# A change to a kernel

A Trainium2 kernel in Tile for eight cores. Each change is traced through the code before it is run; then its result is given, and at the end why.

## The inputs

From the reference program:

~~~python
kernel_name = 'mk_flamingo_gated_d1_seqx_r4_92b591'
~~~

The reference program's inputs, by name, type and shape, before any split over the cores:

~~~text
x: bfloat16 [8, 100, 1024]
ctx_4096: bfloat16 [8, 361, 1024]
g_xattn: bfloat16 [1]
g_ffn: bfloat16 [1]
L0_ffn_W_gate: bfloat16 [1024, 8]
L0_ffn_b_gate: bfloat16 [8]
L0_ffn_W_e: bfloat16 [8, 1024, 1024]
L0_ffn_b_e: bfloat16 [8, 1024]
~~~

## The kernel

This version passes the check below.

~~~python
from concourse import bass, mybir
from concourse.libnrt import get_dma_mask_from_physical, logical_to_physical_core_id, PhysicalAddress
from concourse.kernels.custom_comms.operand import DstId, remote_transfer
BF = mybir.dt.bfloat16
F32 = mybir.dt.float32
ALU = mybir.AluOpType
ACT = mybir.ActivationFunctionType
AX = mybir.AxisListType
ALL = ("core_a", "core_b", "hbm")
NT = 100
NK = 361
D = 1024
NE = 8
C = 64
KC = D // 128
KT = ((0, 128), (128, 128), (256, 105))
EPS = 1e-5
HH = D // 2
QS = ((0, 256), (256, 256))
EORD = (0, 2, 4, 6, 1, 3, 5, 7)
def input_shard_spec():
    return {
        "x": (ALL, None, None),
        "ctx_4096": (ALL, None, None),
        "L0_ffn_W_e": (None, None, "hbm"),
        "L0_ffn_b_e": (None, "hbm"),
    }
def _bits(mask, n, skip=0):
    e = [i for i in range(16) if mask >> i & 1][skip:skip + n]
    assert len(e) == n
    return sum(1 << i for i in e)
class Peers:
    def __init__(self, arm):
        self.rank = arm.logical % NE
        base = arm.logical - self.rank
        self.me = arm.pa
        self.pa = []
        for r in range(NE):
            ph = logical_to_physical_core_id(base + r, arm.pa.node_id, trn_type="TRN2")
            self.pa.append(PhysicalAddress.from_phys(ph))
        assert self.pa[self.rank].phys == arm.pa.phys, (self.pa[self.rank].phys, arm.pa.phys)
    def mask(self, r):
        return get_dma_mask_from_physical(self.me.phys, self.pa[r].phys)
    def id(self, r):
        return DstId(rid=self.pa[r].rid, pnc=self.pa[r].pnc)
def kernel(tc, ins, outs):
    nc = tc.nc
    x, ctx = ins["x"], ins["ctx_4096"]
    Wg, bg = ins["L0_ffn_W_gate"], ins["L0_ffn_b_gate"]
    We, be = ins["L0_ffn_W_e"], ins["L0_ffn_b_e"]
    gx, gf = ins["g_xattn"], ins["g_ffn"]
    out = outs[0]
    with (
        tc.sbuf_pool(name="sb", bufs=1) as sb,
        tc.psum_pool(name="ps", bufs=1) as ps,
    ):
        def T(shape, dt, name):
            return sb.tile(shape, dt, name=name)
        def pm(name="m"):
            return ps.tile([128, 512], F32, tag="m", bufs=6, name=name)
        def pt(shape, name="t", dt=BF):
            return ps.tile(shape, dt, tag="t", bufs=2, name=name)
        xn_m = T([NT, D], BF, "xn_m")
        pk_m = T([NT, 2, NE], BF, "pk_m")
        x1h = T([NT, 2, HH], F32, "x1h")
        og = [T([NT, 4, 2, 2, w], BF, f"og{q}") for q, (o, w) in enumerate(QS)]
        with tc.collective(
            replica_groups=[list(range(NE))],
            shared_outs=[xn_m[:], pk_m[:], x1h[:]] + [g[:] for g in og], sems=3 + 2 * len(QS),
        ) as cc:
            s_xn, s_pk, s_x1 = cc.sems[0:3]
            s_g = [cc.sems[3 + 2 * q:5 + 2 * q] for q in range(len(QS))]
            x_sb = T([NT, D], BF, "x_sb")
            ctx_sb = T([128, 3, D + 18], BF, "ctx_sb")
            w_sb = T([128, NE, KC, HH], BF, "w_sb")
            wg_sb = T([128, KC, 9], BF, "wg_sb")
            b_sb = T([128, NE, HH], BF, "b_sb")
            be_sb = T([NE, HH], BF, "be_sb")
            sm = T([128, 16], BF, "sm")
            ones = T([128, 512], BF, "ones")
            nc.vector.memset(ones[:], 1.0)
            nc.vector.memset(wg_sb[:, :, 8:9], 1.0)
            nc.scalar.dma_start(out=x_sb[:], in_=x[0])
            for t, (o, n) in enumerate(KT):
                nc.sync.dma_start(out=ctx_sb[:n, t, 0:D], in_=ctx[0, o:o + n, :])
            nc.scalar.dma_start(out=wg_sb[:, :, 0:8], in_=Wg[:, :].rearrange("(p k) e -> p k e", k=KC))
            nc.scalar.dma_start(out=sm[:, 0:1], in_=gx[:].unsqueeze(0).broadcast_to([128, 1]))
            nc.scalar.dma_start(out=sm[:, 1:2], in_=gf[:].unsqueeze(0).broadcast_to([128, 1]))
            nc.scalar.dma_start(out=sm[:, 8:16], in_=bg[:].unsqueeze(0).broadcast_to([128, NE]))
            for q, (o, w) in enumerate(QS):
                for e in EORD:
                    nc.sync.dma_start(
                        out=w_sb[:, e, :, o:o + w], in_=We[e, :, o:o + w].rearrange("(p k) h -> p k h", k=KC)
                    )
                if q == 0:
                    nc.sync.dma_start(out=b_sb[:], in_=be[:, :].unsqueeze(0).broadcast_to([128, NE, HH]))
                    nc.sync.dma_start(out=be_sb[:], in_=be[:, :])
            wt = T([128, 1], F32, "wt")
            nc.scalar.activation(wt[:], ones[:, 0:1], ACT.Exp)
            def warm(n):
                m = pm("warm")
                for _ in range(n):
                    nc.tensor.matmul(m[:], ones[:, 0:128], ones[:], start=True, stop=True)
            warm(8)
            ident = T([128, 128], BF, "ident")
            upper = T([128, 128], BF, "upper")
            iot = T([NT, NE, C], BF, "iot")
            nc.gpsimd.affine_select(ident[:], ones[:, 0:128], pattern=[[1, 128]], compare_op=ALU.is_equal, fill=0.0, base=0, channel_multiplier=-1)
            nc.gpsimd.affine_select(upper[:], ones[:, 0:128], pattern=[[1, 128]], compare_op=ALU.is_gt, fill=0.0, base=0, channel_multiplier=-1)
            nc.gpsimd.iota(iot[:], pattern=[[0, NE], [1, C]], base=-128, channel_multiplier=0, allow_small_or_imprecise_dtypes=True)
            tieb = T([NT, NE], F32, "tieb")
            nc.gpsimd.iota(tieb[:], pattern=[[1, NE]], base=0, channel_multiplier=0, allow_small_or_imprecise_dtypes=True)
            identf = T([128, 128], F32, "identf")
            nc.gpsimd.tensor_copy(identf[:], ident[:])
            nmx = T([NT, 128], F32, "nmx")
            nc.gpsimd.memset(nmx[:], 0.0)
            xT = T([128, KC, 128], BF, "xT")
            nc.gpsimd.memset(xT[:, :, NT:128], 1.0)
            mhalf = T([128, 1], F32, "mhalf")
            nc.gpsimd.memset(mhalf[:], -0.5)
            def rstd(var, name):
                r = T([NT, 1], F32, name)
                v = T([NT, 1], F32, name + "v")
                nc.gpsimd.tensor_scalar(v[:], var, EPS, None, op0=ALU.add)
                nc.gpsimd.tensor_tensor(r[:], v[:], mhalf[:NT], op=ALU.pow)
                return r
            ctxT = T([128, KC, 384], BF, "ctxT")
            def ctx_T(t):
                o, n = KT[t]
                cv = ctx_sb[:n, t, 0:D].rearrange("q (p k) -> q k p", k=KC)
                tp = pt([128, KC, 128], "cTp")
                for k in range(KC):
                    nc.tensor.transpose(tp[:, k, 0:n], cv[:, k], ident[:n, :n])
                nc.scalar.copy(ctxT[:, 0:4, o:o + n], tp[:, 0:4, 0:n])
                nc.vector.tensor_copy(ctxT[:, 4:8, o:o + n], tp[:, 4:8, 0:n])
            xv = x_sb[:].rearrange("q (p k) -> q k p", k=KC)
            tpx = pt([128, KC, NT], "xTp")
            for k in range(KC):
                nc.tensor.transpose(tpx[:, k], xv[:, k], ident[:NT, :NT])
            nc.vector.tensor_copy(xT[:, 0:4, 0:NT], tpx[:, 0:4])
            nc.scalar.copy(xT[:, 4:8, 0:NT], tpx[:, 4:8])
            ctx_T(0)
            ctx_T(1)
            ctx_T(2)
            nc.gpsimd.tensor_copy(ctxT[:, :, NK:NK + NE], wg_sb[:, :, 0:8])
            st = T([NT, 2, 6], F32, "st")
            for h in range(2):
                nc.vector.bn_stats(st[:, h], x_sb[:, 512 * h:512 * h + 512])
            mv = T([NT, 2], F32, "mv")
            nc.vector.bn_aggr(mv[:], st[:])
            nc.vector.tensor_scalar(nmx[:, NT:NT + 1], mv[:, 0:1], -1.0, None, op0=ALU.mult)
            rs = rstd(mv[:, 1:2], "rs")
            A = pm("A")
            NS = NK + NE
            for k in range(KC):
                nc.tensor.matmul(A[:, 0:NS], xT[:, k], ctxT[:, k, 0:NS], start=(k == 0), stop=(k == KC - 1))
            tpm = pt([128, NT], "tpm", F32)
            nc.tensor.transpose(tpm[:], nmx[:], identf[:NT, :NT])
            nmT = T([128, NT], F32, "nmT")
            nc.vector.tensor_copy(nmT[:], tpm[:])
            S_sb = T([128, NS], F32, "S_sb")
            nc.scalar.copy(S_sb[:, 0:NK], A[:, 0:NK])
            xw = T([NT, NE], F32, "xw")
            nc.vector.tensor_copy(xw[:], A[:NT, NK:NS])
            nc.tensor.matmul(A[:NT, 0:NK], nmT[:], S_sb[:, 0:NK], start=False, stop=True, skip_group_check=True)
            G = pm("G")
            for t, (o, n) in enumerate(KT):
                for k in range(KC):
                    nc.tensor.matmul(G[:n, 12 * t:12 * t + 9], ctxT[:, k, o:o + n], wg_sb[:, k], start=(k == 0), stop=(k == KC - 1))
            for k in range(KC):
                nc.tensor.matmul(G[:NT, 40:48], ones[:, :NT], wg_sb[:, k, 0:8], start=(k == 0), stop=(k == KC - 1))
            mx = T([NT, 1], F32, "mx")
            nc.vector.reduce_max(mx[:], A[:NT, 0:NK], axis=AX.X)
            nb = T([NT, 1], F32, "nb")
            nc.vector.scalar_tensor_tensor(nb[:], mx[:], -1.0, rs[:], op0=ALU.mult, op1=ALU.mult)
            P = T([NT, NK], BF, "P")
            Z = T([NT, 1], F32, "Z")
            nc.scalar.activation(P[:], A[:NT, 0:NK], ACT.Exp, bias=nb[:], scale=rs[:], accum_out=Z[:])
            th = T([128, 2], F32, "th")
            nc.scalar.activation(th[:], sm[:, 0:2], ACT.Tanh)
            t2h = T([128, 1], F32, "t2h")
            bb = T([NT, NE], F32, "bb")
            for t, (o, n) in enumerate(KT):
                nc.vector.tensor_copy(ctx_sb[:n, t, D:D + 9], G[:n, 12 * t:12 * t + 9])
                nc.vector.tensor_tensor(ctx_sb[:n, t, D + 9:D + 18], G[:n, 12 * t:12 * t + 9], ctx_sb[:n, t, D:D + 9], op=ALU.subtract)
            sw = T([NT, NE], F32, "sw")
            nc.vector.tensor_copy(sw[:], G[:NT, 40:48])
            nc.vector.scalar_tensor_tensor(bb[:], tieb[:], -1e-6, sm[:NT, 8:16], op0=ALU.mult, op1=ALU.add)
            nc.vector.tensor_scalar(t2h[:], th[:, 1:2], 0.5, None, op0=ALU.mult)
            PT = T([128, 3, NT], BF, "PT")
            tp = pt([128, 3, NT], "PTp")
            for t, (o, n) in enumerate(KT):
                nc.tensor.transpose(tp[:n, t], P[:, o:o + n], ident[:NT, :NT])
            nc.vector.tensor_copy(PT[:, 0:2], tp[:, 0:2])
            nc.vector.tensor_copy(PT[:KT[2][1], 2], tp[:KT[2][1], 2])
            tz = T([NT, 1], F32, "tz")
            nc.vector.reciprocal(tz[:], Z[:])
            nc.vector.tensor_tensor(tz[:], tz[:], th[:NT, 0:1], op=ALU.mult)
            x1 = T([NT, D], F32, "x1")
            sq = T([NT, D], BF, "sq")
            cps = [pm("c0"), pm("c1")]
            L = pm("L")
            for t, (o, n) in enumerate(KT):
                for v in range(2):
                    nc.tensor.matmul(L[:NT, 0:9], PT[:n, t], ctx_sb[:n, t, D + 9 * v:D + 9 * v + 9], start=(t == 0 and v == 0), stop=(t == 2 and v == 1))
            for h in range(2):
                for t, (o, n) in enumerate(KT):
                    nc.tensor.matmul(cps[h][:NT], PT[:n, t], ctx_sb[:n, t, 512 * h:512 * h + 512], start=(t == 0), stop=(t == 2))
            tzd = T([NT, 1], F32, "tzd")
            nc.vector.tensor_scalar(tzd[:], tz[:], 1.0 / D, None, op0=ALU.mult)
            m2 = T([NT, 1], F32, "m2")
            nc.vector.scalar_tensor_tensor(m2[:], L[:NT, 8:9], tzd[:], mv[:, 0:1], op0=ALU.mult, op1=ALU.add)
            nm32 = T([NT, 1], F32, "nm32")
            nc.vector.tensor_scalar(nm32[:], m2[:], -1.0 / 32, None, op0=ALU.mult)
            vs = T([NT, 2], F32, "vs")
            for h in range(2):
                hs = slice(512 * h, 512 * h + 512)
                nc.vector.scalar_tensor_tensor(x1[:, hs], cps[h][:NT], tz[:], x_sb[:, hs], op0=ALU.mult, op1=ALU.add)
                nc.scalar.activation(sq[:, hs], x1[:, hs], ACT.Square, bias=nm32[:], scale=1.0 / 32, accum_out=vs[:, h:h + 1])
            u = T([NT, NE], F32, "u")
            nc.vector.scalar_tensor_tensor(u[:], L[:NT, 0:8], tz[:], xw[:], op0=ALU.mult, op1=ALU.add)
            nm2 = T([NT, 1], F32, "nm2")
            nc.vector.tensor_scalar(nm2[:], m2[:], -1.0, None, op0=ALU.mult)
            u2 = T([NT, NE], F32, "u2")
            nc.vector.scalar_tensor_tensor(u2[:], sw[:], nm2[:], u[:], op0=ALU.mult, op1=ALU.add)
            var2 = T([NT, 1], F32, "var2")
            nc.vector.tensor_tensor(var2[:], vs[:, 0:1], vs[:, 1:2], op=ALU.add)
            rs2 = rstd(var2[:], "rs2")
            nmr = T([NT, 1], F32, "nmr")
            nc.vector.tensor_tensor(nmr[:], nm2[:], rs2[:], op=ALU.mult)
            xn = T([NT, D], BF, "xn")
            for h in range(2):
                hs = slice(512 * h, 512 * h + 512)
                nc.scalar.activation(xn[:, hs], x1[:, hs], ACT.Identity, bias=nmr[:], scale=rs2[:])
            lg = T([NT, NE], F32, "lg")
            nc.vector.scalar_tensor_tensor(lg[:], u2[:], rs2[:], bb[:], op0=ALU.mult, op1=ALU.add)
            t8 = T([NT, NE], F32, "t8")
            nc.vector.max(t8[:], lg[:])
            pk = T([NT, 2, NE], BF, "pk")
            msk = pk[:, 1]
            nc.vector.tensor_scalar(msk, lg[:], t8[:, 1:2], None, op0=ALU.is_ge)
            nc.tensor.matmul(L[:NT, 16:24], upper[:NT, :NT], msk, start=True, stop=True)
            pos = T([NT, NE], BF, "pos")
            nc.vector.scalar_tensor_tensor(pos[:], msk, -128.0, L[:NT, 16:24], op0=ALU.mult, op1=ALU.add)
            sel = [T([NT, NE, C], BF, "sel_o"), T([NT, NE, C], BF, "sel_m")]
            nc.vector.tensor_tensor(sel[0][:], iot[:], pos[:].unsqueeze(2).broadcast_to([NT, NE, C]), op=ALU.is_equal)
            pv = pk[:, 0].rearrange("q (j r) -> q j r", r=2)
            pov = pos[:].rearrange("q (j r) -> q j r", r=2)
            for r in range(2):
                nc.gpsimd.tensor_copy(pv[:, :, 1 - r], pov[:, :, r])
            for arm in tc.SwitchCoreId([mybir.EngineType.Pool], n=512):
                p = Peers(arm)
                mate, hb = p.rank ^ 1, p.rank % 2
                lo8, hi8 = _bits(p.mask(mate), 8), _bits(p.mask(mate), 8, 8)
                def snd(sem, trs):
                    cc.remote_dma_fused([
                        remote_transfer(dst_ids=[p.id(r)], dma_engine_mask=m, remote_sem=sem.sem, src=s, dst=d)
                        for r, m, s, d in trs
                    ])
                snd(s_xn, [(mate, lo8 | hi8, xn[:], xn_m[:])])
                snd(s_pk, [(mate, lo8 | hi8, pk[:], pk_m[:])])
                snd(s_x1, [
                    (p.rank, lo8, x1[:, HH * hb:HH * hb + HH], x1h[:, 0]),
                    (mate, hi8, x1[:, HH * (1 - hb):HH * (1 - hb) + HH], x1h[:, 1]),
                ])
            xs = T([128, NE, KC, 128], BF, "xs")
            selT = T([128, 2, 4, NT], BF, "selT")
            mT = T([NE, 2, NT], BF, "mT")
            def compact(b, g):
                src = (xn, xn_m)[b]
                v = src[:].rearrange("q (p k) -> q k p", k=KC)
                si = g if b == 0 else 1 - g
                off = 64 * si
                sv = sel[b][:].rearrange("q (j r) c -> q r j c", r=2)[:, si]
                xv_ = xs[:].rearrange("p (j r) k c -> p r k j c", r=2)[:, g]
                for kp in range(KC // 2):
                    m = pm("xsp")
                    for kk in range(2):
                        nc.tensor.matmul(m[:, 256 * kk:256 * kk + 256], v[:, 2 * kp + kk], sv, start=True, stop=True)
                    d = xv_[:, 2 * kp:2 * kp + 2, :, off:off + 64]
                    s = m[:].rearrange("p (k j c) -> p k j c", k=2, j=4)
                    if kp % 2:
                        nc.vector.tensor_copy(d, s)
                    else:
                        nc.scalar.copy(d, s)
            def sel_T(b):
                tp = pt([128, 5, NT], "selTp")
                sv = sel[b][:].rearrange("q (j r) c -> q j (r c)", r=2)
                for j in range(4):
                    nc.tensor.transpose(tp[:, j], sv[:, j], ident[:NT, :NT])
                nc.tensor.transpose(tp[:NE, 4], msk if b == 0 else pk_m[:, 1], ident[:NT, :NT])
                nc.any.tensor_copy(selT[:, b], tp[:, 0:4])
                nc.any.tensor_copy(mT[:, b], tp[:NE, 4])
            compact(0, 0)
            compact(0, 1)
            sel_T(0)
            cc.wait_inc(s_pk, 16, acquire=[pk_m[:]])
            cc.wait_inc(s_xn, 16, acquire=[xn_m[:]])
            nc.vector.tensor_tensor(sel[1][:], iot[:], pk_m[:, 0].unsqueeze(2).broadcast_to([NT, NE, C]), op=ALU.is_equal)
            compact(1, 0)
            compact(1, 1)
            sel_T(1)
            cc.wait_inc(s_x1, 16, acquire=[x1h[:]])
            z = T([128, 2, 4, HH], BF, "z")
            osb = [T([NT, 2, w], BF, f"osb{q}") for q, (o, w) in enumerate(QS)]
            def ffn(q, e):
                o, w = QS[q]
                m = pm("y")
                for k in range(KC):
                    nc.tensor.matmul(m[:, 0:w], xs[:, e, k], w_sb[:, e, k, o:o + w], start=(k == 0), stop=(k == KC - 1))
                for i in range(2):
                    b = i if e % 2 == 0 else 1 - i
                    r = slice(64 * i, 64 * i + 64)
                    nc.vector.scalar_tensor_tensor(
                        z[r, b, e // 2, o:o + w], b_sb[r, e, o:o + w], -1.0, m[r, 0:w], op0=ALU.mult, op1=ALU.max
                    )
            def combine(q):
                o, w = QS[q]
                for b in range(2):
                    m = pm("o")
                    nc.tensor.matmul(m[:NT, 0:w], mT[:, b], be_sb[:, o:o + w], start=True, stop=False)
                    for j in range(4):
                        nc.tensor.matmul(m[:NT, 0:w], selT[:, b, j], z[:, b, j, o:o + w], start=False, stop=(j == 3))
                    nc.vector.scalar_tensor_tensor(
                        osb[q][:, b], m[:NT, 0:w], t2h[:NT], x1h[:, b, o:o + w], op0=ALU.mult, op1=ALU.add
                    )
            for q in range(len(QS)):
                for e in EORD:
                    ffn(q, e)
                combine(q)
            for arm in tc.SwitchCoreId([mybir.EngineType.Pool, mybir.EngineType.SP], n=512):
                p = Peers(arm)
                hb, s4 = p.rank % 2, p.rank // 2
                m0 = p.mask(0)
                nb_ = bin(m0).count("1") // 2
                for q in range(len(QS)):
                    cc.remote_dma_fused([
                        remote_transfer(dst_ids=[p.id(0)], dma_engine_mask=_bits(m0, nb_, nb_ * b),
                                        remote_sem=s_g[q][p.rank // 4].sem, src=osb[q][:, b],
                                        dst=og[q][:, s4, b ^ hb, hb])
                        for b in range(2)
                    ])
                if p.rank == 0:
                    for q, (o, w) in enumerate(QS):
                        for dd, inc in ((0, 4 * 16), (1, 4 * 8)):
                            cc.wait_inc(s_g[q][dd], inc, acquire=[og[q][:, 2 * dd:2 * dd + 2]])
                            for hb_ in range(2):
                                nc.sync.dma_start(
                                    out=out[4 * dd:4 * dd + 4, :, HH * hb_ + o:HH * hb_ + o + w].rearrange("b q h -> q b h"),
                                    in_=og[q][:, 2 * dd:2 * dd + 2, :, hb_].rearrange("q s b h -> q (s b) h"),
                                )
~~~

## The check

Each version is built for the chip and then run in the instruction-level simulator with its race detector on. The run must end, and the outputs must be finite and agree with the reference within bounds. A version can fail by a data race, a semaphore race, a deadlock, NaN or inf, wrong values, a read of memory that it has not written, or a refusal by the build. The simulator fills memory that was never written with NaN and refuses most reads of bytes that still belong to an earlier tile. Tile gives a tile its slot at its first write; tiles of one tag take their slots in the order in which the code first writes them, while other ready work may be reordered; a deadlock over slots is found when the kernel is built.

## Change 1, to the kernel above

~~~diff
--- before.py
+++ after.py
@@ -18,6 +18,7 @@
 HH = D // 2
 QS = ((0, 256), (256, 256))
 EORD = (0, 2, 4, 6, 1, 3, 5, 7)
+EARLY = 6
 def input_shard_spec():
     return {
         "x": (ALL, None, None),
@@ -57,9 +58,9 @@
         def T(shape, dt, name):
             return sb.tile(shape, dt, name=name)
         def pm(name="m"):
-            return ps.tile([128, 512], F32, tag="m", bufs=6, name=name)
+            return ps.tile([128, 512], F32, tag="m", bufs=5, name=name)
         def pt(shape, name="t", dt=BF):
-            return ps.tile(shape, dt, tag="t", bufs=2, name=name)
+            return ps.tile(shape, dt, tag="t", bufs=3, name=name)
         xn_m = T([NT, D], BF, "xn_m")
         pk_m = T([NT, 2, NE], BF, "pk_m")
         x1h = T([NT, 2, HH], F32, "x1h")
@@ -70,210 +71,230 @@
         ) as cc:
             s_xn, s_pk, s_x1 = cc.sems[0:3]
             s_g = [cc.sems[3 + 2 * q:5 + 2 * q] for q in range(len(QS))]
-            x_sb = T([NT, D], BF, "x_sb")
-            ctx_sb = T([128, 3, D + 18], BF, "ctx_sb")
-            w_sb = T([128, NE, KC, HH], BF, "w_sb")
-            wg_sb = T([128, KC, 9], BF, "wg_sb")
-            b_sb = T([128, NE, HH], BF, "b_sb")
-            be_sb = T([NE, HH], BF, "be_sb")
-            sm = T([128, 16], BF, "sm")
-            ones = T([128, 512], BF, "ones")
-            nc.vector.memset(ones[:], 1.0)
-            nc.vector.memset(wg_sb[:, :, 8:9], 1.0)
-            nc.scalar.dma_start(out=x_sb[:], in_=x[0])
-            for t, (o, n) in enumerate(KT):
-                nc.sync.dma_start(out=ctx_sb[:n, t, 0:D], in_=ctx[0, o:o + n, :])
-            nc.scalar.dma_start(out=wg_sb[:, :, 0:8], in_=Wg[:, :].rearrange("(p k) e -> p k e", k=KC))
-            nc.scalar.dma_start(out=sm[:, 0:1], in_=gx[:].unsqueeze(0).broadcast_to([128, 1]))
-            nc.scalar.dma_start(out=sm[:, 1:2], in_=gf[:].unsqueeze(0).broadcast_to([128, 1]))
-            nc.scalar.dma_start(out=sm[:, 8:16], in_=bg[:].unsqueeze(0).broadcast_to([128, NE]))
-            for q, (o, w) in enumerate(QS):
-                for e in EORD:
+            with tc.manual_schedule(engines={mybir.EngineType.PE, mybir.EngineType.Activation, mybir.EngineType.DVE, mybir.EngineType.SP}):
+                x_sb = T([NT, D], BF, "x_sb")
+                ctx_sb = T([128, 3, D + 18], BF, "ctx_sb")
+                w_sb = T([128, NE, KC, HH], BF, "w_sb")
+                wg_sb = T([128, KC, 9], BF, "wg_sb")
+                b_sb = T([128, NE, HH], BF, "b_sb")
+                be_sb = T([NE, HH], BF, "be_sb")
+                sm = T([128, 16], BF, "sm")
+                gate = T([1, 16], BF, "gate")
+                ones = T([128, 512], BF, "ones")
+                pk = T([NT, 2, NE], BF, "pk")
+                wt = T([128, 1], F32, "wt")
+                nc.vector.memset(wt[:], 0.0)
+                nc.vector.memset(ones[:], 1.0)
+                nc.vector.memset(wg_sb[:, :, 8:9], 1.0)
+                nc.scalar.activation(wt[:], wt[:], ACT.Exp)
+                nc.sync.dma_start(out=ctx_sb[:, 0, 0:D], in_=ctx[0, 0:128, :])
+                nc.scalar.dma_start(out=x_sb[:], in_=x[0])
+                for t, (o, n) in enumerate(KT):
+                    if t:
+                        nc.sync.dma_start(out=ctx_sb[:n, t, 0:D], in_=ctx[0, o:o + n, :])
+                nc.sync.dma_start(out=wg_sb[:, :, 0:8], in_=Wg[:, :].rearrange("(p k) e -> p k e", k=KC))
+                nc.sync.dma_start(out=sm[:, 0:1], in_=gx[:].unsqueeze(0).broadcast_to([128, 1]))
+                nc.sync.dma_start(out=sm[:, 1:2], in_=gf[:].unsqueeze(0).broadcast_to([128, 1]))
+                nc.sync.dma_start(out=sm[:, 8:16], in_=bg[:].unsqueeze(0).broadcast_to([128, NE]))
+                def load_w(q, e):
+                    o, w = QS[q]
                     nc.sync.dma_start(
                         out=w_sb[:, e, :, o:o + w], in_=We[e, :, o:o + w].rearrange("(p k) h -> p k h", k=KC)
                     )
-                if q == 0:
-                    nc.sync.dma_start(out=b_sb[:], in_=be[:, :].unsqueeze(0).broadcast_to([128, NE, HH]))
-                    nc.sync.dma_start(out=be_sb[:], in_=be[:, :])
-            wt = T([128, 1], F32, "wt")
-            nc.scalar.activation(wt[:], ones[:, 0:1], ACT.Exp)
-            def warm(n):
-                m = pm("warm")
-                for _ in range(n):
-                    nc.tensor.matmul(m[:], ones[:, 0:128], ones[:], start=True, stop=True)
-            warm(8)
-            ident = T([128, 128], BF, "ident")
-            upper = T([128, 128], BF, "upper")
-            iot = T([NT, NE, C], BF, "iot")
-            nc.gpsimd.affine_select(ident[:], ones[:, 0:128], pattern=[[1, 128]], compare_op=ALU.is_equal, fill=0.0, base=0, channel_multiplier=-1)
-            nc.gpsimd.affine_select(upper[:], ones[:, 0:128], pattern=[[1, 128]], compare_op=ALU.is_gt, fill=0.0, base=0, channel_multiplier=-1)
-            nc.gpsimd.iota(iot[:], pattern=[[0, NE], [1, C]], base=-128, channel_multiplier=0, allow_small_or_imprecise_dtypes=True)
-            tieb = T([NT, NE], F32, "tieb")
-            nc.gpsimd.iota(tieb[:], pattern=[[1, NE]], base=0, channel_multiplier=0, allow_small_or_imprecise_dtypes=True)
-            identf = T([128, 128], F32, "identf")
-            nc.gpsimd.tensor_copy(identf[:], ident[:])
-            nmx = T([NT, 128], F32, "nmx")
-            nc.gpsimd.memset(nmx[:], 0.0)
-            xT = T([128, KC, 128], BF, "xT")
-            nc.gpsimd.memset(xT[:, :, NT:128], 1.0)
-            mhalf = T([128, 1], F32, "mhalf")
-            nc.gpsimd.memset(mhalf[:], -0.5)
-            def rstd(var, name):
-                r = T([NT, 1], F32, name)
-                v = T([NT, 1], F32, name + "v")
-                nc.gpsimd.tensor_scalar(v[:], var, EPS, None, op0=ALU.add)
-                nc.gpsimd.tensor_tensor(r[:], v[:], mhalf[:NT], op=ALU.pow)
-                return r
-            ctxT = T([128, KC, 384], BF, "ctxT")
-            def ctx_T(t):
-                o, n = KT[t]
-                cv = ctx_sb[:n, t, 0:D].rearrange("q (p k) -> q k p", k=KC)
-                tp = pt([128, KC, 128], "cTp")
+                for e in EORD[:EARLY]:
+                    load_w(0, e)
+                nc.sync.dma_start(out=gate[:], in_=pk[0:1, :, :].rearrange("q a e -> q (a e)"))
+                nc.sync.dma_start(out=b_sb[:], in_=be[:, :].unsqueeze(0).broadcast_to([128, NE, HH]))
+                nc.sync.dma_start(out=be_sb[:], in_=be[:, :])
+                for e in EORD[EARLY:]:
+                    load_w(0, e)
+                for q in range(1, len(QS)):
+                    for e in EORD:
+                        load_w(q, e)
+                def warm(n):
+                    m = pm("warm")
+                    for _ in range(n):
+                        nc.tensor.matmul(m[:], ones[:, 0:128], ones[:], start=True, stop=True)
+                ident = T([128, 128], BF, "ident")
+                upper = T([128, 128], BF, "upper")
+                iot = T([NT, NE, C], BF, "iot")
+                nc.gpsimd.affine_select(ident[:], ones[:, 0:128], pattern=[[1, 128]], compare_op=ALU.is_equal, fill=0.0, base=0, channel_multiplier=-1)
+                nc.gpsimd.affine_select(upper[:], ones[:, 0:128], pattern=[[1, 128]], compare_op=ALU.is_gt, fill=0.0, base=0, channel_multiplier=-1)
+                mhalf = T([128, 1], F32, "mhalf")
+                nc.gpsimd.memset(mhalf[:], -0.5)
+                nc.gpsimd.iota(iot[:], pattern=[[0, NE], [1, C]], base=-128, channel_multiplier=0, allow_small_or_imprecise_dtypes=True)
+                tieb = T([NT, NE], F32, "tieb")
+                nc.gpsimd.iota(tieb[:], pattern=[[1, NE]], base=0, channel_multiplier=0, allow_small_or_imprecise_dtypes=True)
+                ctxT = T([128, KC, 384], BF, "ctxT")
+                nc.gpsimd.tensor_copy(ctxT[:, :, NK:NK + NE], wg_sb[:, :, 0:8])
+                def rstd(var, name):
+                    r = T([NT, 1], F32, name)
+                    v = T([NT, 1], F32, name + "v")
+                    nc.gpsimd.tensor_scalar(v[:], var, EPS, None, op0=ALU.add)
+                    nc.gpsimd.tensor_tensor(r[:], v[:], mhalf[:NT], op=ALU.pow)
+                    return r
+                xT = T([128, KC, NT], BF, "xT")
+                NS = NK + NE
+                A, S = pm("A"), pm("S")
+                def ctx_T(t):
+                    o, n = KT[t]
+                    cv = ctx_sb[:n, t, 0:D].rearrange("q (p k) -> q k p", k=KC)
+                    tp = pt([128, KC, 128], "cTp")
+                    for k in range(KC):
+                        nc.tensor.transpose(tp[:, k, 0:n], cv[:, k], ident[:n, :n])
+                    nc.scalar.copy(ctxT[:, 0:3, o:o + n], tp[:, 0:3, 0:n])
+                    nc.vector.tensor_copy(ctxT[:, 3:8, o:o + n], tp[:, 3:8, 0:n])
+                def row_sums(t):
+                    o, n = KT[t]
+                    for k in range(KC):
+                        nc.tensor.matmul(S[:NT, o:o + n], ones[:, :NT], ctxT[:, k, o:o + n], start=(k == 0), stop=(k == KC - 1))
+                warm(6)
+                ctx_T(0)
+                xv = x_sb[:].rearrange("q (p k) -> q k p", k=KC)
+                tpx = pt([128, KC, NT], "xTp")
                 for k in range(KC):
-                    nc.tensor.transpose(tp[:, k, 0:n], cv[:, k], ident[:n, :n])
-                nc.scalar.copy(ctxT[:, 0:4, o:o + n], tp[:, 0:4, 0:n])
-                nc.vector.tensor_copy(ctxT[:, 4:8, o:o + n], tp[:, 4:8, 0:n])
-            xv = x_sb[:].rearrange("q (p k) -> q k p", k=KC)
-            tpx = pt([128, KC, NT], "xTp")
-            for k in range(KC):
-                nc.tensor.transpose(tpx[:, k], xv[:, k], ident[:NT, :NT])
-            nc.vector.tensor_copy(xT[:, 0:4, 0:NT], tpx[:, 0:4])
-            nc.scalar.copy(xT[:, 4:8, 0:NT], tpx[:, 4:8])
-            ctx_T(0)
-            ctx_T(1)
-            ctx_T(2)
-            nc.gpsimd.tensor_copy(ctxT[:, :, NK:NK + NE], wg_sb[:, :, 0:8])
-            st = T([NT, 2, 6], F32, "st")
-            for h in range(2):
-                nc.vector.bn_stats(st[:, h], x_sb[:, 512 * h:512 * h + 512])
-            mv = T([NT, 2], F32, "mv")
-            nc.vector.bn_aggr(mv[:], st[:])
-            nc.vector.tensor_scalar(nmx[:, NT:NT + 1], mv[:, 0:1], -1.0, None, op0=ALU.mult)
-            rs = rstd(mv[:, 1:2], "rs")
-            A = pm("A")
-            NS = NK + NE
-            for k in range(KC):
-                nc.tensor.matmul(A[:, 0:NS], xT[:, k], ctxT[:, k, 0:NS], start=(k == 0), stop=(k == KC - 1))
-            tpm = pt([128, NT], "tpm", F32)
-            nc.tensor.transpose(tpm[:], nmx[:], identf[:NT, :NT])
-            nmT = T([128, NT], F32, "nmT")
-            nc.vector.tensor_copy(nmT[:], tpm[:])
-            S_sb = T([128, NS], F32, "S_sb")
-            nc.scalar.copy(S_sb[:, 0:NK], A[:, 0:NK])
-            xw = T([NT, NE], F32, "xw")
-            nc.vector.tensor_copy(xw[:], A[:NT, NK:NS])
-            nc.tensor.matmul(A[:NT, 0:NK], nmT[:], S_sb[:, 0:NK], start=False, stop=True, skip_group_check=True)
-            G = pm("G")
-            for t, (o, n) in enumerate(KT):
+                    nc.tensor.transpose(tpx[:, k], xv[:, k], ident[:NT, :NT])
+                nc.scalar.copy(xT[:, 0:3], tpx[:, 0:3])
+                nc.vector.tensor_copy(xT[:, 3:8], tpx[:, 3:8])
+                row_sums(0)
+                ctx_T(1)
                 for k in range(KC):
-                    nc.tensor.matmul(G[:n, 12 * t:12 * t + 9], ctxT[:, k, o:o + n], wg_sb[:, k], start=(k == 0), stop=(k == KC - 1))
-            for k in range(KC):
-                nc.tensor.matmul(G[:NT, 40:48], ones[:, :NT], wg_sb[:, k, 0:8], start=(k == 0), stop=(k == KC - 1))
-            mx = T([NT, 1], F32, "mx")
-            nc.vector.reduce_max(mx[:], A[:NT, 0:NK], axis=AX.X)
-            nb = T([NT, 1], F32, "nb")
-            nc.vector.scalar_tensor_tensor(nb[:], mx[:], -1.0, rs[:], op0=ALU.mult, op1=ALU.mult)
-            P = T([NT, NK], BF, "P")
-            Z = T([NT, 1], F32, "Z")
-            nc.scalar.activation(P[:], A[:NT, 0:NK], ACT.Exp, bias=nb[:], scale=rs[:], accum_out=Z[:])
-            th = T([128, 2], F32, "th")
-            nc.scalar.activation(th[:], sm[:, 0:2], ACT.Tanh)
-            t2h = T([128, 1], F32, "t2h")
-            bb = T([NT, NE], F32, "bb")
-            for t, (o, n) in enumerate(KT):
-                nc.vector.tensor_copy(ctx_sb[:n, t, D:D + 9], G[:n, 12 * t:12 * t + 9])
-                nc.vector.tensor_tensor(ctx_sb[:n, t, D + 9:D + 18], G[:n, 12 * t:12 * t + 9], ctx_sb[:n, t, D:D + 9], op=ALU.subtract)
-            sw = T([NT, NE], F32, "sw")
-            nc.vector.tensor_copy(sw[:], G[:NT, 40:48])
-            nc.vector.scalar_tensor_tensor(bb[:], tieb[:], -1e-6, sm[:NT, 8:16], op0=ALU.mult, op1=ALU.add)
-            nc.vector.tensor_scalar(t2h[:], th[:, 1:2], 0.5, None, op0=ALU.mult)
-            PT = T([128, 3, NT], BF, "PT")
-            tp = pt([128, 3, NT], "PTp")
-            for t, (o, n) in enumerate(KT):
-                nc.tensor.transpose(tp[:n, t], P[:, o:o + n], ident[:NT, :NT])
-            nc.vector.tensor_copy(PT[:, 0:2], tp[:, 0:2])
-            nc.vector.tensor_copy(PT[:KT[2][1], 2], tp[:KT[2][1], 2])
-            tz = T([NT, 1], F32, "tz")
-            nc.vector.reciprocal(tz[:], Z[:])
-            nc.vector.tensor_tensor(tz[:], tz[:], th[:NT, 0:1], op=ALU.mult)
-            x1 = T([NT, D], F32, "x1")
-            sq = T([NT, D], BF, "sq")
-            cps = [pm("c0"), pm("c1")]
-            L = pm("L")
-            for t, (o, n) in enumerate(KT):
-                for v in range(2):
-                    nc.tensor.matmul(L[:NT, 0:9], PT[:n, t], ctx_sb[:n, t, D + 9 * v:D + 9 * v + 9], start=(t == 0 and v == 0), stop=(t == 2 and v == 1))
-            for h in range(2):
-                for t, (o, n) in enumerate(KT):
-                    nc.tensor.matmul(cps[h][:NT], PT[:n, t], ctx_sb[:n, t, 512 * h:512 * h + 512], start=(t == 0), stop=(t == 2))
-            tzd = T([NT, 1], F32, "tzd")
-            nc.vector.tensor_scalar(tzd[:], tz[:], 1.0 / D, None, op0=ALU.mult)
-            m2 = T([NT, 1], F32, "m2")
-            nc.vector.scalar_tensor_tensor(m2[:], L[:NT, 8:9], tzd[:], mv[:, 0:1], op0=ALU.mult, op1=ALU.add)
-            nm32 = T([NT, 1], F32, "nm32")
-            nc.vector.tensor_scalar(nm32[:], m2[:], -1.0 / 32, None, op0=ALU.mult)
-            vs = T([NT, 2], F32, "vs")
-            for h in range(2):
-                hs = slice(512 * h, 512 * h + 512)
-                nc.vector.scalar_tensor_tensor(x1[:, hs], cps[h][:NT], tz[:], x_sb[:, hs], op0=ALU.mult, op1=ALU.add)
-                nc.scalar.activation(sq[:, hs], x1[:, hs], ACT.Square, bias=nm32[:], scale=1.0 / 32, accum_out=vs[:, h:h + 1])
-            u = T([NT, NE], F32, "u")
-            nc.vector.scalar_tensor_tensor(u[:], L[:NT, 0:8], tz[:], xw[:], op0=ALU.mult, op1=ALU.add)
-            nm2 = T([NT, 1], F32, "nm2")
-            nc.vector.tensor_scalar(nm2[:], m2[:], -1.0, None, op0=ALU.mult)
-            u2 = T([NT, NE], F32, "u2")
-            nc.vector.scalar_tensor_tensor(u2[:], sw[:], nm2[:], u[:], op0=ALU.mult, op1=ALU.add)
-            var2 = T([NT, 1], F32, "var2")
-            nc.vector.tensor_tensor(var2[:], vs[:, 0:1], vs[:, 1:2], op=ALU.add)
-            rs2 = rstd(var2[:], "rs2")
-            nmr = T([NT, 1], F32, "nmr")
-            nc.vector.tensor_tensor(nmr[:], nm2[:], rs2[:], op=ALU.mult)
-            xn = T([NT, D], BF, "xn")
-            for h in range(2):
-                hs = slice(512 * h, 512 * h + 512)
-                nc.scalar.activation(xn[:, hs], x1[:, hs], ACT.Identity, bias=nmr[:], scale=rs2[:])
-            lg = T([NT, NE], F32, "lg")
-            nc.vector.scalar_tensor_tensor(lg[:], u2[:], rs2[:], bb[:], op0=ALU.mult, op1=ALU.add)
-            t8 = T([NT, NE], F32, "t8")
-            nc.vector.max(t8[:], lg[:])
-            pk = T([NT, 2, NE], BF, "pk")
-            msk = pk[:, 1]
-            nc.vector.tensor_scalar(msk, lg[:], t8[:, 1:2], None, op0=ALU.is_ge)
-            nc.tensor.matmul(L[:NT, 16:24], upper[:NT, :NT], msk, start=True, stop=True)
-            pos = T([NT, NE], BF, "pos")
-            nc.vector.scalar_tensor_tensor(pos[:], msk, -128.0, L[:NT, 16:24], op0=ALU.mult, op1=ALU.add)
-            sel = [T([NT, NE, C], BF, "sel_o"), T([NT, NE, C], BF, "sel_m")]
-            nc.vector.tensor_tensor(sel[0][:], iot[:], pos[:].unsqueeze(2).broadcast_to([NT, NE, C]), op=ALU.is_equal)
-            pv = pk[:, 0].rearrange("q (j r) -> q j r", r=2)
-            pov = pos[:].rearrange("q (j r) -> q j r", r=2)
-            for r in range(2):
-                nc.gpsimd.tensor_copy(pv[:, :, 1 - r], pov[:, :, r])
-            for arm in tc.SwitchCoreId([mybir.EngineType.Pool], n=512):
-                p = Peers(arm)
-                mate, hb = p.rank ^ 1, p.rank % 2
-                lo8, hi8 = _bits(p.mask(mate), 8), _bits(p.mask(mate), 8, 8)
-                def snd(sem, trs):
-                    cc.remote_dma_fused([
-                        remote_transfer(dst_ids=[p.id(r)], dma_engine_mask=m, remote_sem=sem.sem, src=s, dst=d)
-                        for r, m, s, d in trs
+                    nc.tensor.matmul(S[:NT, 384:385], xT[:, k], ones[:, 0:1], start=(k == 0), stop=(k == KC - 1))
+                nm = T([NT, 1], F32, "nm")
+                nc.vector.tensor_scalar(nm[:], S[:NT, 384:385], -1.0 / D, None, op0=ALU.mult)
+                ctx_T(2)
+                row_sums(1)
+                row_sums(2)
+                nmS = T([NT, NK], F32, "nmS")
+                nc.scalar.activation(nmS[:], S[:NT, 0:NK], ACT.Copy, scale=nm[:])
+                st = T([NT, 2, 6], F32, "st")
+                for h in range(2):
+                    nc.vector.bn_stats(st[:, h], x_sb[:, 512 * h:512 * h + 512])
+                mv = T([NT, 2], F32, "mv")
+                nc.vector.bn_aggr(mv[:], st[:])
+                rs = rstd(mv[:, 1:2], "rs")
+                for k in range(KC):
+                    nc.tensor.matmul(A[:NT, 0:NS], xT[:, k], ctxT[:, k, 0:NS], start=(k == 0), stop=(k == KC - 1))
+                Ac = T([NT, NK], F32, "Ac")
+                mx = T([NT, 1], F32, "mx")
+                nc.vector.tensor_tensor_reduce(Ac[:], A[:NT, 0:NK], nmS[:], 1.0, -3.0e38, ALU.add, ALU.max, mx[:])
+                nb = T([NT, 1], F32, "nb")
+                nc.vector.scalar_tensor_tensor(nb[:], mx[:], -1.0, rs[:], op0=ALU.mult, op1=ALU.mult)
+                P = T([NT, NK], BF, "P")
+                Z = T([NT, 1], F32, "Z")
+                nc.scalar.activation(P[:], Ac[:], ACT.Exp, bias=nb[:], scale=rs[:], accum_out=Z[:])
+                G = pm("G")
+                for k in range(KC):
+                    nc.tensor.matmul(G[:NT, 40:48], ones[:, :NT], wg_sb[:, k, 0:8], start=(k == 0), stop=(k == KC - 1))
+                for t, (o, n) in enumerate(KT):
+                    for k in range(KC):
+                        nc.tensor.matmul(G[:n, 12 * t:12 * t + 9], ctxT[:, k, o:o + n], wg_sb[:, k], start=(k == 0), stop=(k == KC - 1))
+                warm(2)
+                xw = T([NT, NE], F32, "xw")
+                nc.vector.tensor_copy(xw[:], A[:NT, NK:NS])
+                for t, (o, n) in enumerate(KT):
+                    nc.vector.tensor_copy(ctx_sb[:n, t, D:D + 9], G[:n, 12 * t:12 * t + 9])
+                    nc.vector.tensor_tensor(ctx_sb[:n, t, D + 9:D + 18], G[:n, 12 * t:12 * t + 9], ctx_sb[:n, t, D:D + 9], op=ALU.subtract)
+                sw = T([NT, NE], F32, "sw")
+                nc.vector.tensor_copy(sw[:], G[:NT, 40:48])
+                th = T([128, 2], F32, "th")
+                nc.scalar.activation(th[:], sm[:, 0:2], ACT.Tanh)
+                t2h = T([128, 1], F32, "t2h")
+                bb = T([NT, NE], F32, "bb")
+                nc.vector.scalar_tensor_tensor(bb[:], tieb[:], -1e-6, sm[:NT, 8:16], op0=ALU.mult, op1=ALU.add)
+                nc.vector.tensor_scalar(t2h[:], th[:, 1:2], 0.5, None, op0=ALU.mult)
+                PT = T([128, 3, NT], BF, "PT")
+                tp = pt([128, 3, NT], "PTp")
+                for t, (o, n) in enumerate(KT):
+                    nc.tensor.transpose(tp[:n, t], P[:, o:o + n], ident[:NT, :NT])
+                nc.scalar.copy(PT[:, 0:1], tp[:, 0:1])
+                nc.vector.tensor_copy(PT[:, 1:2], tp[:, 1:2])
+                nc.vector.tensor_copy(PT[:KT[2][1], 2], tp[:KT[2][1], 2])
+                tz = T([NT, 1], F32, "tz")
+                nc.vector.reciprocal(tz[:], Z[:])
+                nc.vector.tensor_tensor(tz[:], tz[:], th[:NT, 0:1], op=ALU.mult)
+                tzd = T([NT, 1], F32, "tzd")
+                nc.vector.tensor_scalar(tzd[:], tz[:], 1.0 / D, None, op0=ALU.mult)
+                x1 = T([NT, D], F32, "x1")
+                sq = T([NT, D], BF, "sq")
+                cps = [pm("c0"), pm("c1")]
+                L = pm("L")
+                for t, (o, n) in enumerate(KT):
+                    for v in range(2):
+                        nc.tensor.matmul(L[:NT, 0:9], PT[:n, t], ctx_sb[:n, t, D + 9 * v:D + 9 * v + 9], start=(t == 0 and v == 0), stop=(t == 2 and v == 1))
+                for h in range(4):
+                    for t, (o, n) in enumerate(KT):
+                        nc.tensor.matmul(cps[h // 2][:NT, 256 * (h % 2):256 * (h % 2) + 256], PT[:n, t], ctx_sb[:n, t, 256 * h:256 * h + 256], start=(t == 0), stop=(t == 2))
+                warm(8)
+                nm2 = T([NT, 1], F32, "nm2")
+                m2 = T([NT, 1], F32, "m2")
+                nm32 = T([NT, 1], F32, "nm32")
+                nc.vector.scalar_tensor_tensor(m2[:], L[:NT, 8:9], tzd[:], nm[:], op0=ALU.mult, op1=ALU.subtract)
+                nc.vector.tensor_scalar(nm32[:], m2[:], -1.0 / 32, None, op0=ALU.mult)
+                vs = T([NT, 4], F32, "vs")
+                for h in range(4):
+                    hs = slice(256 * h, 256 * h + 256)
+                    nc.vector.scalar_tensor_tensor(x1[:, hs], cps[h // 2][:NT, 256 * (h % 2):256 * (h % 2) + 256], tz[:], x_sb[:, hs], op0=ALU.mult, op1=ALU.add)
+                    nc.scalar.activation(sq[:, hs], x1[:, hs], ACT.Square, bias=nm32[:], scale=1.0 / 32, accum_out=vs[:, h:h + 1])
+                u = T([NT, NE], F32, "u")
+                nc.vector.scalar_tensor_tensor(u[:], L[:NT, 0:8], tz[:], xw[:], op0=ALU.mult, op1=ALU.add)
+                nc.vector.tensor_scalar(nm2[:], m2[:], -1.0, None, op0=ALU.mult)
+                u2 = T([NT, NE], F32, "u2")
+                nc.vector.scalar_tensor_tensor(u2[:], sw[:], nm2[:], u[:], op0=ALU.mult, op1=ALU.add)
+                var2 = T([NT, 1], F32, "var2")
+                nc.vector.tensor_reduce(var2[:], vs[:], axis=AX.X, op=ALU.add)
+                rs2 = rstd(var2[:], "rs2")
+                nmr = T([NT, 1], F32, "nmr")
+                nc.vector.tensor_tensor(nmr[:], nm2[:], rs2[:], op=ALU.mult)
+                xn = T([NT, D], BF, "xn")
+                nc.scalar.activation(xn[:, 0:384], x1[:, 0:384], ACT.Identity, bias=nmr[:], scale=rs2[:])
+                nc.scalar.activation(xn[:, 384:768], x1[:, 384:768], ACT.Identity, bias=nmr[:], scale=rs2[:])
+                lg = T([NT, NE], F32, "lg")
+                nc.vector.scalar_tensor_tensor(lg[:], u2[:], rs2[:], bb[:], op0=ALU.mult, op1=ALU.add)
+                t8 = T([NT, NE], F32, "t8")
+                nc.vector.max(t8[:], lg[:])
+                msk = pk[:, 1]
+                nc.vector.tensor_scalar(msk, lg[:], t8[:, 1:2], None, op0=ALU.is_ge)
+                nc.tensor.matmul(L[:NT, 16:24], upper[:NT, :NT], msk, start=True, stop=True)
+                nc.vector.tensor_scalar(xn[:, 768:1024], x1[:, 768:1024], rs2[:], nmr[:], op0=ALU.mult, op1=ALU.add)
+                pos = T([NT, NE], BF, "pos")
+                nc.vector.scalar_tensor_tensor(pos[:], msk, -128.0, L[:NT, 16:24], op0=ALU.mult, op1=ALU.add)
+                sel = [T([NT, NE, C], BF, "sel_o"), T([NT, NE, C], BF, "sel_m")]
+                def make_sel(b, src, r):
+                    v = lambda a: a.rearrange("q (j r) c -> q r j c", r=2)[:, r]
+                    pr = src.rearrange("q (j r) -> q r j", r=2)[:, r]
+                    nc.vector.tensor_tensor(v(sel[b][:]), v(iot[:]), pr.unsqueeze(2).broadcast_to([NT, 4, C]), op=ALU.is_equal)
+                make_sel(0, pos[:], 0)
+                pv = pk[:, 0].rearrange("q (j r) -> q j r", r=2)
+                pov = pos[:].rearrange("q (j r) -> q j r", r=2)
+                for r in range(2):
+                    nc.vector.tensor_copy(pv[:, :, 1 - r], pov[:, :, r])
+                make_sel(0, pos[:], 1)
+                for arm in tc.SwitchCoreId([mybir.EngineType.Pool], n=512):
+                    p = Peers(arm)
+                    mate, hb = p.rank ^ 1, p.rank % 2
+                    lo8, hi8 = _bits(p.mask(mate), 8), _bits(p.mask(mate), 8, 8)
+                    def snd(sem, trs):
+                        cc.remote_dma_fused([
+                            remote_transfer(dst_ids=[p.id(r)], dma_engine_mask=m, remote_sem=sem.sem, src=s, dst=d)
+                            for r, m, s, d in trs
+                        ])
+                    snd(s_xn, [(mate, lo8 | hi8, xn[:], xn_m[:])])
+                    snd(s_pk, [(mate, lo8 | hi8, pk[:], pk_m[:])])
+                    snd(s_x1, [
+                        (p.rank, lo8, x1[:, HH * hb:HH * hb + HH], x1h[:, 0]),
+                        (mate, hi8, x1[:, HH * (1 - hb):HH * (1 - hb) + HH], x1h[:, 1]),
                     ])
-                snd(s_xn, [(mate, lo8 | hi8, xn[:], xn_m[:])])
-                snd(s_pk, [(mate, lo8 | hi8, pk[:], pk_m[:])])
-                snd(s_x1, [
-                    (p.rank, lo8, x1[:, HH * hb:HH * hb + HH], x1h[:, 0]),
-                    (mate, hi8, x1[:, HH * (1 - hb):HH * (1 - hb) + HH], x1h[:, 1]),
-                ])
-            xs = T([128, NE, KC, 128], BF, "xs")
-            selT = T([128, 2, 4, NT], BF, "selT")
-            mT = T([NE, 2, NT], BF, "mT")
-            def compact(b, g):
-                src = (xn, xn_m)[b]
-                v = src[:].rearrange("q (p k) -> q k p", k=KC)
-                si = g if b == 0 else 1 - g
-                off = 64 * si
-                sv = sel[b][:].rearrange("q (j r) c -> q r j c", r=2)[:, si]
-                xv_ = xs[:].rearrange("p (j r) k c -> p r k j c", r=2)[:, g]
-                for kp in range(KC // 2):
+                xs = T([128, NE, KC, 128], BF, "xs")
+                selT = T([128, 2, 4, NT], BF, "selT")
+                mT = T([NE, 2, NT], BF, "mT")
+                def compact(b, g, kp):
+                    src = (xn, xn_m)[b]
+                    v = src[:].rearrange("q (p k) -> q k p", k=KC)
+                    si = g if b == 0 else 1 - g
+                    off = 64 * si
+                    sv = sel[b][:].rearrange("q (j r) c -> q r j c", r=2)[:, si]
+                    xv_ = xs[:].rearrange("p (j r) k c -> p r k j c", r=2)[:, g]
                     m = pm("xsp")
                     for kk in range(2):
                         nc.tensor.matmul(m[:, 256 * kk:256 * kk + 256], v[:, 2 * kp + kk], sv, start=True, stop=True)
@@ -283,51 +304,63 @@
                         nc.vector.tensor_copy(d, s)
                     else:
                         nc.scalar.copy(d, s)
-            def sel_T(b):
-                tp = pt([128, 5, NT], "selTp")
-                sv = sel[b][:].rearrange("q (j r) c -> q j (r c)", r=2)
-                for j in range(4):
-                    nc.tensor.transpose(tp[:, j], sv[:, j], ident[:NT, :NT])
-                nc.tensor.transpose(tp[:NE, 4], msk if b == 0 else pk_m[:, 1], ident[:NT, :NT])
-                nc.any.tensor_copy(selT[:, b], tp[:, 0:4])
-                nc.any.tensor_copy(mT[:, b], tp[:NE, 4])
-            compact(0, 0)
-            compact(0, 1)
-            sel_T(0)
-            cc.wait_inc(s_pk, 16, acquire=[pk_m[:]])
-            cc.wait_inc(s_xn, 16, acquire=[xn_m[:]])
-            nc.vector.tensor_tensor(sel[1][:], iot[:], pk_m[:, 0].unsqueeze(2).broadcast_to([NT, NE, C]), op=ALU.is_equal)
-            compact(1, 0)
-            compact(1, 1)
-            sel_T(1)
-            cc.wait_inc(s_x1, 16, acquire=[x1h[:]])
-            z = T([128, 2, 4, HH], BF, "z")
-            osb = [T([NT, 2, w], BF, f"osb{q}") for q, (o, w) in enumerate(QS)]
-            def ffn(q, e):
-                o, w = QS[q]
-                m = pm("y")
-                for k in range(KC):
-                    nc.tensor.matmul(m[:, 0:w], xs[:, e, k], w_sb[:, e, k, o:o + w], start=(k == 0), stop=(k == KC - 1))
-                for i in range(2):
-                    b = i if e % 2 == 0 else 1 - i
-                    r = slice(64 * i, 64 * i + 64)
-                    nc.vector.scalar_tensor_tensor(
-                        z[r, b, e // 2, o:o + w], b_sb[r, e, o:o + w], -1.0, m[r, 0:w], op0=ALU.mult, op1=ALU.max
-                    )
-            def combine(q):
-                o, w = QS[q]
-                for b in range(2):
-                    m = pm("o")
-                    nc.tensor.matmul(m[:NT, 0:w], mT[:, b], be_sb[:, o:o + w], start=True, stop=False)
+                def sel_T(b):
+                    tp = pt([128, 5, NT], "selTp")
+                    sv = sel[b][:].rearrange("q (j r) c -> q j (r c)", r=2)
                     for j in range(4):
-                        nc.tensor.matmul(m[:NT, 0:w], selT[:, b, j], z[:, b, j, o:o + w], start=False, stop=(j == 3))
-                    nc.vector.scalar_tensor_tensor(
-                        osb[q][:, b], m[:NT, 0:w], t2h[:NT], x1h[:, b, o:o + w], op0=ALU.mult, op1=ALU.add
-                    )
-            for q in range(len(QS)):
-                for e in EORD:
-                    ffn(q, e)
-                combine(q)
+                        nc.tensor.transpose(tp[:, j], sv[:, j], ident[:NT, :NT])
+                    nc.tensor.transpose(tp[:NE, 4], msk if b == 0 else pk_m[:, 1], ident[:NT, :NT])
+                    nc.scalar.copy(selT[:, b], tp[:, 0:4])
+                    nc.scalar.copy(mT[:, b], tp[:NE, 4])
+                z = T([128, 2, 4, HH], BF, "z")
+                osb = [T([NT, 2, w], BF, f"osb{q}") for q, (o, w) in enumerate(QS)]
+                def ffn(q, e):
+                    o, w = QS[q]
+                    m = pm("y")
+                    for k in range(KC):
+                        nc.tensor.matmul(m[:, 0:w], xs[:, e, k], w_sb[:, e, k, o:o + w], start=(k == 0), stop=(k == KC - 1))
+                    for i in range(2):
+                        b = i if e % 2 == 0 else 1 - i
+                        r = slice(64 * i, 64 * i + 64)
+                        nc.vector.scalar_tensor_tensor(
+                            z[r, b, e // 2, o:o + w], b_sb[r, e, o:o + w], -1.0, m[r, 0:w], op0=ALU.mult, op1=ALU.max
+                        )
+                def combine(q):
+                    o, w = QS[q]
+                    for b in range(2):
+                        m = pm("o")
+                        nc.tensor.matmul(m[:NT, 0:w], mT[:, b], be_sb[:, o:o + w], start=True, stop=False)
+                        for j in range(4):
+                            nc.tensor.matmul(m[:NT, 0:w], selT[:, b, j], z[:, b, j, o:o + w], start=False, stop=(j == 3))
+                        nc.vector.scalar_tensor_tensor(
+                            osb[q][:, b], m[:NT, 0:w], t2h[:NT], x1h[:, b, o:o + w], op0=ALU.mult, op1=ALU.add
+                        )
+                for g in range(2):
+                    for kp in range(4):
+                        compact(0, g, kp)
+                sel_T(0)
+                cc.wait_inc(s_pk, 16, acquire=[pk_m[:]])
+                cc.wait_inc(s_xn, 16, acquire=[xn_m[:]])
+                for r in (1, 0):
+                    make_sel(1, pk_m[:, 0], r)
+                for kp in range(4):
+                    compact(1, 0, kp)
+                cc.wait_inc(s_x1, 16, acquire=[x1h[:]])
+                ffn(0, EORD[0])
+                compact(1, 1, 0)
+                compact(1, 1, 1)
+                ffn(0, EORD[1])
+                compact(1, 1, 2)
+                compact(1, 1, 3)
+                ffn(0, EORD[2])
+                sel_T(1)
+                for e in EORD[3:]:
+                    ffn(0, e)
+                combine(0)
+                for q in range(1, len(QS)):
+                    for e in EORD:
+                        ffn(q, e)
+                    combine(q)
             for arm in tc.SwitchCoreId([mybir.EngineType.Pool, mybir.EngineType.SP], n=512):
                 p = Peers(arm)
                 hb, s4 = p.rank % 2, p.rank // 2
~~~

### Trace

1. The diff, hunk by hunk.
 - Constants: adds `EARLY = 6`, which splits the eight entries of `EORD`.
 - Pools: PSUM tag "m" goes from 6 to 5 slots, tag "t" from 2 to 3.
 - Main body: everything up to the last `SwitchCoreId` goes under `tc.manual_schedule` for PE, Activation, DVE and SP.
 - Load part: `pk` is created early; a new tile `gate` [1, 16] is the target of an SP DMA that reads `pk`; weight loads are split around it; the small loads move to SP; `wt` is set by memset.
 - Attention part: `nmx`, `identf`, `nmT`, `S_sb` and the accumulate onto `A` go; `S`, `nm`, `nmS`, `Ac` and `tensor_tensor_reduce` come; `xT` shrinks to NT columns.
 - Middle: x1, squares and `vs` in four quarters; `xn` in three pieces; `sel` in halves by `make_sel`; the `pk[:, 0]` copies move from Pool to DVE.
 - Tail: `compact` takes `kp`; group (1, 1) is interleaved with `ffn`; `sel_T` copies on ScalarE.

2. PSUM space. Each `pm` tile is 512 fp32, 2 KiB, one bank. The largest `pt` tile is [128, 8, 128] bf16, also 2 KiB. 5 + 3 = 8 banks, and the Trainium skill's PSUM page gives eight. Closed by the sum.

3. Can five "m" slots lock? First writes occur in this order: warm(6), S, A, G, warm(2), L, c0, c1, warm(8), then the `xsp` tiles. `A, S = pm("A"), pm("S")` is only creation; `row_sums(0)` writes S first. The sixth, L, needs a freed slot, such as the first, whose only accessors are the warm matmuls. c0, c1 and warm(8) need freed slots too: S's slot ends with `nm` and `nmS`, A's slot ends at `nc.vector.tensor_copy(xw[:], A[:NT, NK:NS])`, and G's slot ends at `sw`. All those reads stand before the new first writes on their engines. The first `xsp` takes a freed bank too. Closed.

4. Does S survive its several `start=True` groups in one bank? The groups are columns 0:128, 384:385, 128:256 and 256:361, and each runs its eight matmuls before the next begins. The skill states that a first matmul clears bits over the bank, not data, so finished columns keep their values. The read of `S[:NT, 384:385]` by VectorE stands before `row_sums(1)`; Tile orders same-bank accesses. The later quarters of `cps` are likewise whole groups in sequence.

5. The new arithmetic. `nm` is sum(x) times -1/D, so -mean. `nmS` is the row sum of ctx times -mean, and `Ac` is x·ctx plus that: the same centred score. `m2 = L8*tzd - nm` adds the mean back. `vs` has four columns and `tensor_reduce` sums four. `xn` pieces 0:384, 384:768 and 768:1024 cover 1024. `tensor_tensor_reduce` takes one input from PSUM and one from SBUF, within the skill's one-PSUM-input limit for VectorE.

6. Selection and tail. `make_sel` with r = 0 and 1 covers all eight experts of each `sel`. `compact(0, g, kp)` and `compact(1, ...)` cover every kp 0 to 3 for g 0 and 1. First ffn trips use e = 0, 2, 4, which are g = 0, filled by `compact(0,0,*)` and `compact(1,0,*)`. The first odd expert, e = 1, comes in `EORD[3:]` = 6, 1, 3, 5, 7, after both `compact(1, 1, ...)` pairs. `combine(0)` stands after `sel_T(1)` and after the `s_x1` wait. Closed.

7. Moved loads. `for e in EORD[:EARLY]` gives 0, 2, 4, 6, 1, 3; the rest gives 5, 7; q = 1 gives all eight. All sixteen blocks of `w_sb` are written. `wt` now has `nc.vector.memset(wt[:], 0.0)` before the in-place Exp. `ctxT[:, :, NK:NK + NE]` is copied after the `wg_sb` DMA in the code.

8. The gate. The line is `nc.sync.dma_start(out=gate[:], in_=pk[0:1, :, :].rearrange("q a e -> q (a e)"))`. Shape: [1, 2, 8] becomes [1, 16], matching `gate`. Who writes `pk` before this? Its creation `pk = T([NT, 2, NE], BF, "pk")` writes nothing. The writers are `nc.vector.tensor_scalar(msk, lg[:], t8[:, 1:2], ...)` with `msk = pk[:, 1]`, and `nc.vector.tensor_copy(pv[:, :, 1 - r], pov[:, :, r])`. Both stand far below, after the attention part.

9. Could the DMA nevertheless wait for those later writes, as the name `gate` suggests? Dependencies come from the access history in the order the code is traced. At the gate, the history of `pk` is empty, so there is no read-after-write edge. The later writes of `pk` get the opposite edge: they must wait for the gate's read. Nothing else writes `pk`, and no memset covers it. `gate` itself is read by nothing, but the DMA still reads 32 bytes of partition 0.

10. What does that read meet? `pk` gets its slot at its first write, and at this read no write exists. Either the read is refused for lack of a written tile or the bytes hold the never-written filling. Both are a read of memory that was not written. SP reaches it after the ctx, small and six weight loads, none of which waits on `pk`; no schedule places the write first, since the traced edge is write after read.

11. Could a cycle be reported instead? If the slot waits for the first write and that write waits for the gate's read, a build could see a deadlock over the slot. The printed lines do not show how a read of a slotless tile is treated, so this remains the lesser alternative. A data race is not the likely form, as the two accesses are tracked.

12. Weighing. Space, slot order, accumulation groups, score algebra and expert coverage all close. The one certain fault is the SP read of `pk` ahead of both of its writers, met early and on every schedule. The forecast is failure by a read of unwritten memory, with a slot deadlock as second possibility.

Verdict before the run: it reads memory that it has not written, or goes out of bounds (chance of passing: 5 in 100).

### Result

The version read memory that it had not written, or went out of bounds.

~~~text
concourse.bass_interp.WorkerFailure: Worker process crashed during simulation: 1 (exit code 1), 2 (exit code 1), 3 (exit code 1), 4 (exit code 1), 5 (exit code 1), 6 (exit code 1), 7 (exit code 1), 8 (exit code 1)
Worker 1 raised RuntimeError: Attempt to read data for sbuf tensor pk_119 (id: 20) accessed memory that's uninitialized
(The other workers' errors are in this exception's `raised`, and on stderr.)
~~~

## Trying a fix

Steps 8 to 10 already found this fault. The message's sbuf tensor `pk_119` (id: 20) is `pk`, read by the `gate` DMA ahead of its writers; workers 1 to 8 all crash. The gate and the loads behind it belong after those writers; a memset of `pk` would leave nothing to wait for.

~~~diff
--- before.py
+++ after.py
@@ -104,12 +104,4 @@
                 for e in EORD[:EARLY]:
                     load_w(0, e)
-                nc.sync.dma_start(out=gate[:], in_=pk[0:1, :, :].rearrange("q a e -> q (a e)"))
-                nc.sync.dma_start(out=b_sb[:], in_=be[:, :].unsqueeze(0).broadcast_to([128, NE, HH]))
-                nc.sync.dma_start(out=be_sb[:], in_=be[:, :])
-                for e in EORD[EARLY:]:
-                    load_w(0, e)
-                for q in range(1, len(QS)):
-                    for e in EORD:
-                        load_w(q, e)
                 def warm(n):
                     m = pm("warm")
@@ -271,4 +263,12 @@
                     nc.vector.tensor_copy(pv[:, :, 1 - r], pov[:, :, r])
                 make_sel(0, pos[:], 1)
+                nc.sync.dma_start(out=gate[:], in_=pk[0:1, :, :].rearrange("q a e -> q (a e)"))
+                nc.sync.dma_start(out=b_sb[:], in_=be[:, :].unsqueeze(0).broadcast_to([128, NE, HH]))
+                nc.sync.dma_start(out=be_sb[:], in_=be[:, :])
+                for e in EORD[EARLY:]:
+                    load_w(0, e)
+                for q in range(1, len(QS)):
+                    for e in EORD:
+                        load_w(q, e)
                 for arm in tc.SwitchCoreId([mybir.EngineType.Pool], n=512):
                     p = Peers(arm)
~~~

All 16 values of `pk[0:1]` are then written before the gate: eight by `msk`, eight by the two copies. SP holds the later loads behind it, and no writer of `pk` needs them, so no cycle arises. `b_sb`, `be_sb` and ten `w_sb` blocks still precede `ffn` and `combine`, and space is unchanged. The remaining risk is a fault that the early crash hid, such as the new reduce or the interleaved tail. Chance of passing: 83 in 100.

The patched version passed the check.

The pass confirms that the gate's read now follows all of `pk`'s writers, and that no second fault in the new reduce or the interleaved tail stops the check; the patched version was not run on a chip. It cures the fault and keeps the whole change: the later SP loads wait behind the gate, as intended. Right after the copies into `pv`, above `make_sel(0, pos[:], 1)`, would serve too.

## Why change 1 failed

Rule: a read is ordered only behind writes traced before it. It comes from the way Tile derives dependencies, from accesses in traced order; the refusal of unwritten bytes is the simulator's.

In the kernel before the change `pk` was created just before its writers, and nothing read it earlier.

On a chip the 32 stale bytes would go into `gate`, which nothing printed reads, so no result changes; only the intended delay is lost. The checker alone objects (not run on a chip).

The trace in hindsight. The forecast was right. Steps 8 to 10 decided it. The slot count of step 3 holds: L is the sixth first write, warm(8) the ninth and `xsp` the tenth, over five slots. Its words "All those reads stand before the new first writes on their engines" are loose: the readers run on DVE and ScalarE while the first writes are matmuls on PE, so what holds is that the reads stand earlier in the traced order, on other engines. The failing run settles step 11: the build gave a program, so no slot deadlock. The pass of the patched version bears out that the rest of the change, closed in steps 2 to 7, holds under the check.

To carry over. When an instruction is added that reads a tile, for its data or only as a gate, check that the writes it must follow are traced above it; it waits for no write traced below it, and bytes that no write above it covers are read unwritten.
